# A change to a kernel

A Trainium2 kernel in raw Bass. Each change is traced through the code before it is run; then its result is given, and at the end why.

## The inputs

From the reference program:

~~~python
kernel_name = 'mk_adaln_d1_jaxref_r4_8c4e5a'
~~~

The reference program's inputs, by name, type and shape:

~~~text
L0_attn_x: float32 [8, 1024, 256]
L0_attn_Wq_w: float32 [256, 256]
L0_attn_Wq_b: float32 [256]
L0_attn_Wk_w: float32 [256, 256]
L0_attn_Wk_b: float32 [256]
L0_attn_Wv_w: float32 [256, 256]
L0_attn_Wv_b: float32 [256]
L0_attn_Wo_w: float32 [256, 256]
L0_attn_Wo_b: float32 [256]
L0_ffn_W_fc: float32 [1024, 256]
L0_ffn_W_proj: float32 [256, 1024]
L0_c: float32 [8, 256]
L0_wmod: float32 [256, 1536]
~~~

## The kernel

This version passes the check below. Parts that the changes do not touch are left out, as marked.

~~~python
from contextlib import ExitStack
import concourse.bass as bass
from concourse import mybir
F32 = mybir.dt.float32
BF16 = mybir.dt.bfloat16
ACT = mybir.ActivationFunctionType
ALU = mybir.AluOpType
AX_X = mybir.AxisListType.X
B, S, D, H, DK = 8, 1024, 256, 16, 16
FF = 4 * D
P = 128
NB = S // P
NT = D // P
NF = FF // P
QH = 4
NQ = H // QH
BANK = 512
HALF = 256
EPS = 1e-5
MASKED = -1e30
STEPS = 5
# ... lines 22 to 24 left out
KROWS = NPROD * DK
MROWS = 2 * NB
# ... lines 27 to 37 left out
    [(5, 640, 1024), (7, 896, 1024)],
]
NU = len(UNITS)
MIXED = 2
TRI = 3
NG = B * NQ
NUNIT = NG * NU
# ... lines 45 to 51 stand in the diff
        TILES += [[(_hh, 7, 0)], [(_hh, 6, 0), (_hh, 0, 896)], [(_hh, 5, 0), (_hh, 1, 768)], [(_hh, 4, 0), (_hh, 2, 640)]]
    TILES.append([(2 * _p, 3, 0), (2 * _p + 1, 3, 512)])
SLOTS = 40
SLOT_OF = {7: 0, 6: 8, 0: 15, 5: 16, 1: 22, 4: 24, 2: 29, 3: 32}
TILES_AT = {1: [0, 1, 2], 2: [3, 4, 5], 3: [6, 7, 8], 4: [9, 10, 11], 5: [12, 13, 14], 6: [15, 16, 17]}
TURN_AT = 7
OUT_AT = 7
FRONT = {(2, 1): ('T1', 0), (1, 0): ('T1', 1), (1, 1): ('T1', 2), (5, 0): ('T1', 3), (3, 1): ('QK', 0), (5, 1): ('QK', 1), (6, 0): ('QK', 2), (13, 0): ('QK', 3), (15, 0): ('QK', 4), (16, 1): ('QK', 5), (17, 0): ('QK', 6), (15, 1): ('V', 0), (19, 1): ('QK', 7), (24, 0): ('V', 1), (21, 1): ('V', 2), (29, 0): ('V', 3), (30, 0): ('BH', 0), (31, 0): ('BT', 0)}
BACK = {(8, 0): ('AT', 0), (8, 1): ('AT', 1), (9, 0): ('AT', 2), (12, 0): ('AT', 3), (10, 0): ('O', 0), (11, 0): ('O', 1), (12, 1): ('O', 2), (14, 0): ('O', 3), (18, 0): ('T2', 0), (18, 1): ('T2', 1), (20, 1): ('T2', 2), (24, 1): ('T2', 3), (19, 0): ('F1', 0), (20, 0): ('F1', 1), (21, 0): ('F1', 2), (23, 0): ('F1', 3), (26, 1): ('F1', 4), (27, 0): ('F1', 5), (27, 1): ('F1', 6), (28, 0): ('F1', 7), (32, 0): ('F1', 8), (32, 1): ('F1', 9), (33, 0): ('F1', 10), (35, 0): ('F1', 11), (38, 0): ('F1', 12), (39, 0): ('F1', 13), (40, 0): ('F1', 14), (40, 1): ('F1', 15)}
QUANTA = {22: (3, 1, 0, 0), 23: (0, 0, 1, 1), 25: (1, 0, 2, 0), 26: (0, 2, 3, 0), 28: (0, 1, 0, 1), 29: (1, 1, 1, 2), 31: (2, 1, 1, 2), 32: (1, 0, 1, 0), 34: (1, 1, 1, 0), 35: (0, 1, 1, 2), 37: (1, 1, 0, 1), 38: (2, 0, 3, 0), 41: (1, 2, 0, 2), 43: (2, 2, 0, 0), 44: (1, 0, 1, 1), 36: (0, 0, 0, 1), 42: (0, 0, 2, 0), 30: (0, 0, 1, 0), 24: (0, 0, 1, 1), 45: (0, 0, 0, 1), 40: (1, 0, 0, 0)}
# ... lines 62 to 71 left out
def backs(n):
    b = n // PERIOD
    return [(r, n - PERIOD * (r + 1)) for r in (b - 2, b - 1) if 0 <= r < B]
def placed(n):
    out = [None, None]
    b, at = divmod(n, PERIOD)
    for k in range(2):
        if b == 0 and (at, k) in FIRST:
            out[k] = FIRST[at, k]
        if 1 <= b < B - 1 and (at, k) in FRONT:
# ... lines 82 to 88 stand in the diff
    return out
# ... lines 90 to 95 stand in the diff
                out[place].append((r, no // (2 * NF), no // NF % 2, no % NF))
            at += count
    return out
def sums_ended(n, place):
    return [(r, c, i) for r, c, i, k in quanta(n)[place] if k == NF - 1]
CHUNK_END = [max(q for q in QUANTA if sum(sum(QUANTA[k]) for k in QUANTA if k < q) < 2 * NF * (c + 1)) for c in range(4)]
LN2_AT = {13: (0, 1), 14: (2, 3, 4, 5), 15: (6, 7)}
BACK_ENDED = [0]
for _n in range(LAST):
    BACK_ENDED.append(BACK_ENDED[-1] + sum(len(sums_ended(_n, _k)) for _k in range(4)))
PROLOGUE = [("T1", 0, n) for n in range(4)] + [("QK", 0, n) for n in range(8)] + [("V", 0, n) for n in range(4)]
PIECE_NO = {}
for _piece in PROLOGUE:
    PIECE_NO[_piece] = len(PIECE_NO)
for _n in range(LAST):
# ... lines 111 to 117 stand in the diff
    return [(g, k) for k in TILES_AT.get(n % NU, ())] if 0 <= n < NUNIT and g < NG else []
def turned_out(n):
    g = (n - OUT_AT) // NU - 1
    return g if n % NU == OUT_AT and 0 <= g < NG else None
RING_NO = {}
for _k in range(len(TILES)):
    RING_NO["m", 0, _k] = len(RING_NO)
for _n in range(LAST):
    if 0 <= _n - LAG_R < NUNIT:
        for _k in range(2):
            RING_NO["r", _n - LAG_R, _k] = len(RING_NO)
    for _g, _k in tiles_of(_n):
        RING_NO["m", _g, _k] = len(RING_NO)
    if turned_out(_n) is not None:
        RING_NO["o", turned_out(_n), 0] = len(RING_NO)
def turns(n):
    g = n // NU + 1
    return g if n % NU == TURN_AT and 0 <= n < NUNIT and g < NG else None
def mixed(n):
    return 0 <= n - LAG_P < NUNIT and (n - LAG_P) % NU == MIXED
def score_slots():
    out, held, at = {}, [None, None], 0
    steps = [[*PROLOGUE, ("turn", 0, 0)]]
    for n in range(LAST):
        p = placed(n)
        st = [("st", n, hh) for hh in range(QH)] if n < NUNIT else [None] * QH
# ... lines 144 to 149 stand in the diff
                out[item] = at, held[at]
                held[at] = item
                at = 1 - at
    return out
SCORE_SLOT = score_slots()
def columns(u):
    out, at = [], 0
    for strip in UNITS[u]:
        out.append((strip, at))
        at += strip[2] - strip[1]
    return out
C_ID, C_MQ, C_MT, C_SEL, C_DS, C_U, C_AB, C_OH = 0, 128, 256, 384, 390, 428, 444, 448
# ... lines 162 to 190 left out
def spike_levels():
    import numpy as np
    levels = []
# ... lines 194 to 200 left out
def build(nc, x, wqT, wkT, wvT, woT, bq, bk, bv, bo, wfcT, wprojT, cT, wmod, consts, out):
    gate_dram = nc.dram_tensor("gate_scratch", (B, 2 * D), F32).ap()
    part_dram = [nc.dram_tensor(f"{n}_parts", (2, D, NPROD, S), BF16).ap() for n in "qk"]
    levels = spike_levels()
    with ExitStack() as ctx:
        def sb(name, shape, dt=F32):
            return ctx.enter_context(nc.sbuf_tensor(name, shape, dt))
        def sem(name):
            return ctx.enter_context(nc.semaphore(name))
# ... lines 210 to 214 left out
        x_in = sb("x_in", [P, NB, D])
# ... lines 216 to 219 left out
        gT = sb("gT", [P, NF, HALF])
# ... lines 221 to 224 left out
        w_proj = sb("w_proj", [P, NF, D])
# ... lines 226 to 239 left out
        gates = sb("gates", [P, 2, D])
        modc = sb("modc", [P, 2, 2 * NT, B])
        ln_stats = sb("ln_stats", [P, NB, 6])
        mv1, mv2 = sb("mv1", [P, NB, 2]), sb("mv2", [P, NB, 2])
        rstd1, rstd2 = sb("rstd1", [P, NB]), sb("rstd2", [P, NB])
        ln_a = sb("ln_a", [P, NB])
        ln_b = sb("ln_b", [P, NB])
        eps = sb("eps", [P, 1])
# ... lines 248 to 256 left out
        ef = e[:, :, :, :].rearrange("p s h n -> p (s h n)")
# ... lines 258 to 273 left out
        ring = [ctx.enter_context(nc.psum_tensor(f"ring{i}", [P, 2 * BANK], F32)) for i in range(2)]
        score = [ctx.enter_context(nc.psum_tensor(f"score{i}", [P, BANK], F32)) for i in range(2)]
        sums = ctx.enter_context(nc.psum_tensor("sums", [P, BANK], F32))
        pv = ctx.enter_context(nc.psum_tensor("pv", [P, BANK], F32))
        consts_in, weights_in, ffn_in = sem("consts_in"), sem("weights_in"), sem("ffn_in")
        mod_exp, mod_own, silu, mod_product, gates_made, gates_stored, ready, onehot = (
            sem(n) for n in ("mod_exp", "mod_own", "silu", "mod_product", "gates_made", "gates_stored", "ready", "onehot"))
        mod_in, onehot_in = sem("mod_in"), sem("onehot_in")
        mixed_done = sem("mixed_done")
        st_ready, e1_done, piece_ready, piece_evac = (sem(n) for n in ("st_ready", "e1_done", "piece_ready", "piece_evac"))
        ring_ready, ring_free = sem("ring_ready"), sem("ring_free")
        d_ready, r_log, r_exp, r_newton, r_hi, r_rest, r_mid, rp_ready = (
            sem(n) for n in ("d_ready", "r_log", "r_exp", "r_newton", "r_hi", "r_rest", "r_mid", "rp_ready"))
        e2_done, pv_done, pv_evac, o_rec = (sem(n) for n in ("e2_done", "pv_done", "pv_evac", "o_rec"))
        max_done, max_hi, max_lo, turn_ready, turned, m_in = (
            sem(n) for n in ("max_done", "max_hi", "max_lo", "turn_ready", "turned", "m_in"))
# ... lines 290 to 296 stand in the diff
        x2_ready = sem("x2_ready")
        stats1_done, aggr1, log1, exp1_done, newton1 = (
            sem(n) for n in ("stats1_done", "aggr1", "log1", "exp1_done", "newton1"))
        stats2_done, aggr2, log2, exp2_done, newton2 = (
            sem(n) for n in ("stats2_done", "aggr2", "log2", "exp2_done", "newton2"))
        xn1 = [sem("xn1_first"), sem("xn1_second")]
        xn2 = [sem("xn2_first"), sem("xn2_second")]
# ... lines 304 to 321 stand in the diff
            x_rows = x.rearrange("b (t p) d -> p b t d", p=P)
            o_rows = out.rearrange("b (t p) d -> p b t d", p=P)
            gate_rows = gate_dram.rearrange("b (a n) -> b a n", a=2)
            def load_x(r):
                sp.dma_start(x_in[:, :, :], x_rows[:, r, :, :]).then_inc(xin_in, 16)
            def store_parts(r, n):
                no = QK_NO["QK", r, n]
                ot, t, half = n // 4, n // 2 % 2, n % 2
                sp.wait_ge(split_lo, no + 1)
                for at, copies, part, of in (QP, KP)[t]:
                    src = parts_of(no)[:, part:part + of, :]
                    if of < copies:
                        src = src.to_broadcast([P, copies, BANK])
                    sp.dma_start(part_dram[t][r % 2, P * ot:P * ot + P, at:at + copies, BANK * half:BANK * half + BANK],
                                 src).then_inc(stored[no % 2], 16)
            def load_stacks(g):
                b, f0 = g // NQ, QH * DK * (g % NQ)
                if g >= 2:
                    sp.wait_ge(st_ready, QH * NU * (g - 1))
                for par in range(2):
                    no = QK_NO["QK", b, 4 * (g % NQ // 2) + 2 + par]
                    sp.wait_ge(stored[no % 2], 48 * (no // 2 + 1))
# ... lines 344 to 354 left out
            own = slice(KROWS, KROWS + MROWS)
# ... lines 356 to 366 left out
            for pair in range(2):
                for stacked, dram in ((q_st, part_dram[0]), (k_st, part_dram[1])):
                    sp.dma_start(stacked[0:KROWS, 0, 2 * pair:2 * pair + 2, :],
                                 dram[0, 2 * DK * pair:2 * DK * pair + 2 * DK, :, :].rearrange("(h d) a n -> (d a) h n", h=2)).then_inc(first_stack[pair], 16)
            sp.wait_ge(gates_made, 1)
            sp.dma_start(gate_dram, gate_sb).then_inc(gates_stored, 16)
# ... lines 373 to 376 left out
            sp.dma_start(w_fc[:, :, :], wfcT.rearrange("(k p) n -> p k n", p=P)).then_inc(ffn_in, 16)
            sp.dma_start(w_proj[:, :, :], wprojT.rearrange("(f p) n -> p f n", p=P)).then_inc(ffn_in, 16)
            load_maxima(0)
            def step(n):
                b, s = divmod(n, PERIOD)
                if n < NUNIT and n % NU == 0 and n // NU + 1 < NG:
                    load_stacks(n // NU + 1)
                if n < NUNIT and s == 26 and b + 2 < B:
                    if b:
                        piece_full(sp, "T2", b - 1, 3)
                    piece_full(sp, "T1", b + 1, 3)
                    load_x(b + 2)
                for piece in placed(n - 1):
                    if piece and piece[0] == "QK":
                        store_parts(piece[1], piece[2])
# ... lines 392 to 398 stand in the diff
                    if q == max(4, CHUNK_END[3] + 4 - PERIOD):
                        if r:
# ... lines 401 to 418 stand in the diff
                slot, before = SCORE_SLOT[item]
                if before and before[0] == "st":
                    pe.wait_ge(e1_done, QH * before[1] + before[2] + 1)
                elif before and before[0] == "turn":
                    pe.wait_ge(turned, before[1] + 1)
                elif before:
                    piece_done(pe, *before)
                return score[slot][:, :]
            def ring_slot(*item):
                no = RING_NO[item]
                if no >= 2:
                    pe.wait_ge(ring_free, no - 1)
                return ring[no % 2]
            def turn(ps, src, n):
                half, ft = n // NT, n % NT
# ... lines 434 to 444 left out
            def piece(item):
                kind, r, n = item
                ps = score_bank(*item)
                if kind == "T1":
                    pe.wait_ge(xn1[n // NT], 4 * (r + 1))
                    mm = turn(ps, x_in, n)
                elif kind == "QK":
                    ot, t, half = n // 4, n // 2 % 2, n % 2
                    piece_done(pe, "T1", r, 2 * half + 1)
                    for k in range(NT):
                        mm = pe.matmul(ps, (w_q, w_k)[t][:, k, P * ot:P * ot + P], hT1[:, k, BANK * half:BANK * half + BANK],
                                       start=(k == 0), stop=(k == NT - 1))
                elif kind == "V":
                    piece_done(pe, "T1", r, 2 * (n // 2) + 1)
                    mm = tokens_by(ps, hT1, n, w_v)
                elif kind == "BH":
                    piece_done(pe, "V", r, 3)
                    for j in range(1, NB):
                        mm = pe.matmul(ps[own_rows, 0:H * VW], u_ind[:, NB - 1 - j:2 * NB - 1 - j], v1[:, r % 2, j, :, :].rearrange("p h c -> p (h c)"),
                                       start=(j == 1), stop=(j == NB - 1))
                elif kind == "BT":
                    piece_done(pe, "BH", r, 0)
                    for g in range(NQ):
                        mm = pe.transpose(ps[:, NB * g:NB * g + NB], suf_t[:, QH * g:QH * g + QH, :].rearrange("i h c -> i (h c)"), id_f[own_rows, own_rows])
                elif kind == "AT":
                    pe.wait_ge(ring_free, RING_NO["o", NQ * r + NQ - 1, 0] + 1)
                    mm = turn(ps, tok, n)
                elif kind == "O":
                    piece_done(pe, "AT", r, 2 * (n // 2) + 1)
                    mm = tokens_by(ps, hT2, n, w_o, b_out)
                elif kind == "T2":
                    pe.wait_ge(xn2[n // NT], 4 * (r + 1))
                    mm = turn(ps, x_in, n)
                elif kind == "F1":
                    c, pair = divmod(n, 4)
                    if r == 0 and n == 0:
                        pe.wait_ge(ffn_in, 32)
                    piece_done(pe, "T2", r, 2 * (c // 2) + 1)
                    for i in range(2):
                        for k in range(NT):
                            f = 2 * pair + i
                            mm = pe.matmul(ps[:, HALF * i:HALF * i + HALF], w_fc[:, k, P * f:P * f + P], hT2[:, k, HALF * c:HALF * c + HALF],
                                           start=(k == 0), stop=(k == NT - 1))
                mm.then_inc(piece_ready, 1)
# ... lines 489 to 499 left out
            def maxima(g, k):
# ... lines 501 to 505 left out
                for hh, i, off in TILES[k]:
                    q = q_st[0:KROWS, g % 2, hh, P * i:P * i + P]
                    c, end, diag = off, off + P * (i + 1), off + P * i
                    while c < end:
                        stop = min(end, (c // BANK + 1) * BANK)
                        own = c <= diag < stop
# ... lines 512 to 517 left out
            def turn_maxima(g):
                view = score_bank("turn", g, 0).bitcast(BF16)
                pe.wait_ge(max_lo, g + 1)
                for i in range(NB):
                    at = SLOT_OF[i]
# ... lines 523 to 549 left out
            def strip_products(m, strip, c, start):
                j, qa, qb = strip
                at = BANK * (qa // BANK)
# ... lines 553 to 574 left out
            def one_over_sums(m, pair):
                slot = ring_slot("r", m, pair)
                pe.wait_ge(rp_ready, m // TRI + 1)
                for c in range(2):
                    row = 2 * (m % TRI) + c
                    for i in range(2):
                        own = slice(32 * (2 * pair + i), 32 * (2 * pair + i) + 32)
# ... lines 582 to 590 left out
            def columns_of(m):
                for n in range(2 * NT):
                    at, col = B * n, 3 * D * m + P * n
# ... lines 594 to 620 left out
            def step(n):
                first, second = placed(n)
                single = quanta(n)
                tiles = tiles_of(n)
                places = {0: (), 1: (3,), 2: (0, 1), 3: (0, 1, 3), 4: (0, 1, 2, 3)}[len(tiles)]
                at = {place: tile for place, tile in zip(places, tiles)}
# ... lines 627 to 657 left out
                if n < NUNIT:
                    scores(n, 3)
                if 2 in at:
                    maxima(*at[2])
                if second:
                    piece(second)
                if 3 in at:
                    maxima(*at[3])
                if turned_out(n) is not None:
                    outputs(turned_out(n))
                for item in single[3]:
                    quantum(n, *item)
# ... lines 670 to 688 stand in the diff
                if kind == "T1":
                    modulate(ps, hT1, r, 0, n // NT, n % NT)
                elif kind == "QK":
                    no = QK_NO[item]
                    ot, t = n // 4, n // 2 % 2
                    if no >= 8:
                        act.wait_ge(split_lo, no - 1)
                        act.wait_ge(stored[no % 2], 48 * (no // 2))
                    act.activation(whole_of(no), ps, ACT.Identity, bias=b_qk[:, t, ot:ot + 1])
                    act.activation(parts_of(no)[:, 0, :], ps, ACT.Identity, bias=b_qk[:, t, ot:ot + 1]).then_inc(piece_evac, 1)
                elif kind == "V":
                    if r >= 2:
                        act.wait_ge(pv_done, blocks(PERIOD * (r - 1) + LAG_P - 1))
                    act.copy(v1[:, r % 2, 2 * n:2 * n + 2, :, 0:DK], ps.rearrange("p (i h d) -> p i h d", i=2, d=DK)).then_inc(piece_evac, 1)
                elif kind == "BH":
                    act.copy(suf_t[:, :, 0:VW], ps[own_rows, 0:H * VW].rearrange("i (h c) -> i h c", h=H)).then_inc(piece_evac, 1)
                elif kind == "BT":
                    if r >= 2:
                        act.wait_ge(pv_evac, 2 * NQ * (r - 1))
                    act.copy(suf[:, r % 2, :, :], ps[:, 0:NQ * NB].rearrange("p (g i) -> p g i", g=NQ)).then_inc(piece_evac, 1)
                elif kind == "AT":
                    act.copy(hT2[:, n % NT, BANK * (n // NT):BANK * (n // NT) + BANK], ps).then_inc(piece_evac, 1)
                elif kind == "T2":
# ... lines 712 to 718 stand in the diff
                    act.wait_ge(lif, counted(r, c))
                act.activation(n1[:, D * i:D * i + D], sums[:, HALF:HALF + D], ACT.Copy, scale=-1.0).then_inc(back_evac, 1)
            def take_turned(g):
                if g:
                    act.wait_ge(m_in, 16 * QH * g)
                act.wait_ge(turn_ready, g + 1)
                act.copy(m_sb[0:QH * MROWS, :], score[SCORE_SLOT["turn", g, 0][0]][:, :].bitcast(BF16)[0:QH * MROWS, :]).then_inc(turned, 1)
            def first_exp(n, hh):
                if hh == 0 and n >= ES:
                    act.wait_ge(pv_done, blocks(n))
                if hh == 0 and mixed(n):
                    act.wait_ge(mixed_done, (n - LAG_P) // NU + 1)
                act.wait_ge(st_ready, QH * n + hh + 1)
                act.activation(e[:, n % ES, hh, :], score[SCORE_SLOT["st", n, hh][0]][:, :], ACT.Exp, scale=DK ** -0.5).then_inc(e1_done, 1)
            def second_exp(m):
                act.wait_ge(ring_free, RING_NO["r", m, 1] + 1)
                v = e[:, m % ES, :, :]
                act.activation(v, v, ACT.Exp).then_inc(e2_done, 1)
            def sum_log(t):
# ... lines 738 to 740 left out
                act.activation(r_a[:, :], sums[:, 0:HALF], ACT.Ln).then_inc(r_log, 1)
# ... lines 742 to 759 left out
            def step(n):
# ... lines 761 to 784 left out
                if n < NUNIT:
# ... lines 786 to 788 left out
                if n < NUNIT:
                    first_exp(n, 3)
                if second:
                    take(second)
                for item in sums_ended(n, 3):
                    take_sum(*item)
                if s == 34 and b + 2 < B:
# ... lines 796 to 826 stand in the diff
                if k == 0 and g:
                    dve.wait_ge(turn_ready, g)
                hh, (local, shared) = TILES[k][0][0], divmod(k, 9)
                if shared < 8:
                    t = shared % 4
                    dve.tensor_reduce(negmax[:, hh, 8 * t:8 * t + 8], slot[:, :].rearrange("p (a n) -> p a n", n=P), AX_X, ALU.max,
                                      negate=True).then_inc(ring_free, 1)
                else:
                    dve.tensor_reduce(negmax[:, hh:hh + 2, 32:36], slot[:, :].rearrange("p (h a n) -> p h a n", h=2, n=P), AX_X, ALU.max,
                                      negate=True).then_inc(ring_free, 1)
            def split_maxima(g):
                hi, lo = (maxp[:, :, a, :].rearrange("p w h -> p h w") for a in range(2))
                dve.wait_ge(ring_free, RING_NO["m", g, len(TILES) - 1] + 1)
# ... lines 840 to 842 left out
            def times_inverse(m, pair):
# ... lines 844 to 846 left out
                dve.tensor_tensor(v, ring[no % 2][:, :].rearrange("p (i n) -> p i n", i=2), v, ALU.mult).then_inc(ring_free, 1)
            def invert(t):
                dve.wait_ge(r_exp, t + 1)
                dve.tensor_tensor(r_b[:, :], sums[:, 0:HALF], r_a[:, :], ALU.mult).then_inc(r_newton, 1)
# ... lines 851 to 864 left out
            def divide_outputs(g):
# ... lines 866 to 874 left out
                dve.tensor_tensor(tok[:, :, f0:f0 + QH * DK].rearrange("p i (h d) -> p i h d", d=DK),
                                  v[:, :, :, 0:DK], rc.unsqueeze(3).to_broadcast([P, NB, QH, DK]), ALU.mult).then_inc(ring_free, 1)
            def count_spikes(r, c, k):
                if k == 0:
                    dve.wait_ge(back_evac, 8 * r + 2 * c + 2)
                    dve.wait_ge(out_stored, 16 * (4 * r + c))
                    dve.tensor_scalar(acc[:, :], n1[:, :], -levels[0], None, ALU.is_lt).then_inc(lif, 1)
                else:
                    dve.wait_ge(lif, counted(r, c) + k)
                    dve.scalar_tensor_tensor(out=acc[:, :], in0=n1[:, :], scalar=-levels[k], in1=acc[:, :],
                                             op0=ALU.is_lt, op1=ALU.add).then_inc(lif, 1)
            def take_output(item):
                kind, r, n = item
                piece_full(dve, *item)
# ... lines 889 to 895 stand in the diff
                    dve.tensor_scalar(x_in[:, i, :], src[:, i, :], mv[:, i, 0:1], rstd[:, i:i + 1], ALU.subtract, ALU.mult).then_inc(done, 1)
            def split_first(n):
                no = QK_NO["QK", 0, n]
                f, p3 = whole_of(no), parts_of(no)
                piece_done(dve, "QK", 0, n)
                dve.tensor_tensor(p3[:, 1, :], f, p3[:, 0, :], ALU.subtract).then_inc(split_mid, 1)
# ... lines 902 to 905 left out
            dve.memset(eps[:, :], EPS)
            dve.memset(v1[:, :, :, :, DK:VW], 1.0)
            dve.wait_ge(xin_in, 16)
            for i in range(NB):
                ins = stats(x_in, ln_stats, i)
            ins.then_inc(stats1_done, 1)
# ... lines 912 to 916 left out
            dve.tensor_scalar(c_e, c_e, 1.0, None, ALU.add).then_inc(mod_own, 1)
# ... lines 918 to 963 left out
            def first_norm(n, r, k):
                if k in range(4):
# ... lines 966 to 968 left out
                    ins = stats(x_in, ln_stats, 2 * k + 1)
# ... lines 970 to 976 left out
            def step(n):
# ... lines 978 to 989 left out
                tiles = tiles_of(n)
                for g, k in tiles[:1]:
                    maxima(g, k)
                for g, k in tiles[1:]:
                    maxima(g, k)
                    if k == len(TILES) - 1:
                        split_maxima(g)
                if second and second[0] == "O":
                    take_output(second)
                if turned_out(n) is not None:
                    divide_outputs(turned_out(n))
                if b + 2 < B:
# ... lines 1002 to 1008 stand in the diff
                            dve.wait_ge(x2_ready, 4 * r + i // 2 + 1)
                            ins = stats(x_res, ln_stats, i)
                        if s == max(LN2_AT):
                            ins.then_inc(stats2_done, 1)
                            aggregate(r, stats2_done, ln_stats, mv2, ln_b, aggr2)
# ... lines 1014 to 1025 stand in the diff
                pool.wait_ge(own, 4 * r + 4)
                for i in tiles:
                    pool.tensor_scalar(x_in[:, i, :], src[:, i, :], mv[:, i, 0:1], rstd[:, i:i + 1], ALU.subtract, ALU.mult).then_inc(done, 1)
            def finish(item):
                kind, r, n = item
                if kind == "QK":
                    no = QK_NO[item]
                    f, p3 = whole_of(no), parts_of(no)
                    piece_done(pool, *item)
                    pool.tensor_tensor(p3[:, 1, :], f, p3[:, 0, :], ALU.subtract).then_inc(split_mid, 1)
                    pool.wait_ge(split_mid, no + 1)
# ... lines 1037 to 1043 stand in the diff
                    pool.tensor_tensor(xr, xr, x_in[:, 2 * n:2 * n + 2, :], ALU.add).then_inc(x2_ready, 1)
                elif kind == "F1":
                    piece_done(pool, *item)
                    v = gT[:, 2 * (n % 4):2 * (n % 4) + 2, :]
                    pool.tensor_tensor(v, v, v, ALU.mult).then_inc(squared, 1)
            def count_spikes(r, c, k):
                if k == 0:
                    pool.wait_ge(back_evac, 8 * r + 2 * c + 2)
                    if r or c:
                        pool.wait_ge(out_stored, 16 * (4 * r + c))
                    pool.tensor_scalar(acc[:, :], n1[:, :], -levels[k], None, ALU.is_lt).then_inc(lif, 1)
                else:
                    done = counted(r, c) + 2 * k
                    pool.wait_ge(lif, done - 1)
                    pool.tensor_scalar(below[:, :], n1[:, :], -levels[k], None, ALU.is_lt).then_inc(lif, 1)
                    pool.wait_ge(lif, done)
                    pool.tensor_tensor(acc[:, :], acc[:, :], below[:, :], ALU.add).then_inc(lif, 1)
            def split_inverses(t):
                part = r_p[:, t % 2, :]
                if t >= 2:
                    pool.wait_ge(ring_ready, RING_NO["r", TRI * (t - 1) - 1, 1] + 1)
                pool.wait_ge(r_newton, 2 * t + 2)
                pool.tensor_scalar(part, r_b[:, :], ab[:, 0:1], None, ALU.mult).then_inc(r_hi, 1)
                pool.wait_ge(r_hi, t + 1)
                pool.tensor_tensor(r_a[:, :], r_b[:, :], part, ALU.add).then_inc(r_rest, 1)
                pool.wait_ge(r_rest, t + 1)
                pool.tensor_scalar(part, r_a[:, :], ab[:, 1:2], None, ALU.mult).then_inc(r_mid, 1)
                pool.wait_ge(r_mid, t + 1)
                pool.tensor_tensor(part, r_a[:, :], part, ALU.add).then_inc(rp_ready, 1)
            pool.wait_ge(onehot_in, 16)
            pool.wait_ge(xn1[1], 4)
            for par in range(2):
                for hh in range(QH):
                    ins = pool.tensor_copy(k_st[KROWS:KROWS + MROWS, par, hh, :], c_sb[KROWS:KROWS + MROWS, C_OH:C_OH + S])
            ins.then_inc(onehot, 1)
# ... lines 1079 to 1082 left out
                finish(item)
            def step(n):
                b, s = divmod(n, PERIOD)
                t = n // TRI - 1
                if n % TRI == 0 and 0 <= t < NUNIT // TRI:
                    split_inverses(t)
                for item in placed(n):
# ... lines 1090 to 1107 stand in the diff
                            pool.tensor_tensor(a, a, x_res[:, 2 * c:2 * c + 2, :], ALU.add).then_inc(fin, 1)
                for r, k in ([(b + 2, s - 35)] if b + 2 < B else []) + ([(1, n - 5)] if b == 0 else []):
                    if k == 0:
# ... lines 1111 to 1116 stand in the diff
    from concourse.bass_utils import run_bass_kernel_spmd as _run
    nc = _bacc.Bacc("TRN2", target_bir_lowering=False, num_devices=1)
    i = {k: _np.asarray(v) for k, v in inputs.items()}
    c = i["L0_c"]
    arrays = {
        "x": i["L0_attn_x"],
# ... lines 1123 to 1125 left out
        "cT": c.T.reshape(NT, P, B).transpose(1, 0, 2).reshape(P, NT * B),
# ... lines 1127 to 1134 left out
~~~

## The check

Each version is built for the chip and then run in the instruction-level simulator with its race detector on. The run must end, and the outputs must be finite and agree with the reference within bounds. A version can fail by a data race, a semaphore race, a deadlock, NaN or inf, wrong values, a read of memory that it has not written, or a refusal by the build. The simulator fills memory that was never written with NaN and refuses most reads of bytes that still belong to an earlier tile.

## Change 1, to the kernel above

~~~diff
--- before.py
+++ after.py
@@ -45,7 +45,8 @@
 PERIOD = NQ * NU
 ES = 7
 LAG_R, LAG_E, LAG_P = 5, 6, 7
-LAST = NUNIT + 54
+LAST = NUNIT + 14
+LB = B - 1
 TILES = []
 for _p in range(2):
     for _hh in (2 * _p, 2 * _p + 1):
@@ -82,7 +83,7 @@
             kind, no = FRONT[at, k]
             out[k] = kind, b + 1, no
         for r, q in backs(n):
-            if (q, k) in BACK:
+            if (q, k) in BACK and (r < LB or BACK[q, k][0] in ("AT", "O")):
                 assert out[k] is None
                 kind, no = BACK[q, k]
                 out[k] = kind, r, no
@@ -90,6 +91,8 @@
 def quanta(n):
     out = [[], [], [], []]
     for r, q in backs(n):
+        if r == LB:
+            continue
         at = sum(sum(QUANTA[k]) for k in QUANTA if k < q)
         for place, count in enumerate(QUANTA.get(q, ())):
             for no in range(at, at + count):
@@ -111,7 +114,11 @@
     for _piece in placed(_n):
         if _piece:
             PIECE_NO[_piece] = len(PIECE_NO)
-EVAC_NO = {p: k for k, p in enumerate(p for p in PIECE_NO if p[0] != "O")}
+TAIL = [("T2", LB, 0), ("T2", LB, 1), *(("F1", LB, n) for n in range(4)), ("T2", LB, 2), ("T2", LB, 3), *(("F1", LB, n) for n in range(4, 16))]
+for _piece in TAIL:
+    PIECE_NO[_piece] = len(PIECE_NO)
+OWN_NO = {p: k for k, p in enumerate(p for p in PIECE_NO if p[0] == "O")}
+EVAC_NO = {p: k for k, p in enumerate(p for p in PIECE_NO if p not in OWN_NO)}
 QK_NO = {p: k for k, p in enumerate(sorted((p for p in PIECE_NO if p[0] == "QK"), key=PIECE_NO.get))}
 def tiles_of(n):
     g = n // NU + 1
@@ -144,6 +151,7 @@
         turn = ("turn", turns(n), 0) if turns(n) is not None else None
         begin = [p[0], st[0]] if mixed(n) else [st[0], p[0]]
         steps.append([*begin, st[1], turn, st[2], st[3], p[1]])
+    steps.append(TAIL)
     for order in steps:
         for item in order:
             if item is not None:
@@ -290,7 +298,7 @@
         stack = [sem("stack0"), sem("stack1")]
         split_mid, split_rest, split_lo = (sem(n) for n in ("split_mid", "split_rest", "split_lo"))
         stored = [sem("stored0"), sem("stored1")]
-        bias_step, o_evac = sem("bias_step"), sem("o_evac")
+        bias_step, own_evac = sem("bias_step"), sem("own_evac")
         xin_in, back_ready, cols_ready = (sem(n) for n in ("xin_in", "back_ready", "cols_ready"))
         gate_in = [sem("attention_gate_in"), sem("ffn_gate_in")]
         res_in = [sem(f"res{c}_in") for c in range(4)]
@@ -304,18 +312,29 @@
         squared, lif, fin, out_stored = (sem(n) for n in ("squared", "lif", "fin", "out_stored"))
         zeroed = sem("zeroed")
         first_stack = [sem("first_stack0"), sem("first_stack1")]
+        last_sum, last_step, last_fin, last_in, last_stored = (
+            sem(n) for n in ("last_sum", "last_step", "last_fin", "last_in", "last_stored"))
         back_sum, back_evac = sem("back_sum"), sem("back_evac")
+        def slot_of(k):
+            return ef[:, QH * BANK * k:QH * BANK * (k + 1)]
+        last_g = [slot_of(1 + c).rearrange("p (f n) -> p f n", f=NF) for c in range(4)]
+        last_x = slot_of(5).rearrange("p (i d) -> p i d", d=D)
+        last_acc = slot_of(6).rearrange("p (i d) -> p i d", d=D)
+        def last_bank(no):
+            return ring[no // 2 % 2][:, BANK * (no % 2):BANK * (no % 2) + D]
         def piece_done(eng, *piece):
-            if piece[0] == "O":
-                eng.wait_ge(o_evac, 4 * piece[1] + piece[2] + 1)
+            if piece in OWN_NO:
+                eng.wait_ge(own_evac, OWN_NO[piece] + 1)
             else:
                 eng.wait_ge(piece_evac, EVAC_NO[piece] + 1)
         def piece_full(eng, *piece):
             eng.wait_ge(piece_ready, PIECE_NO[piece] + 1)
         def blocks(n):
             return n - LAG_P + 1
+        def by_vector(r, c):
+            return r == B - 2 and CHUNK_END[c] + 1 >= PERIOD
         def counted(r, c):
-            return (2 * STEPS - 1) * (4 * r + c) if r < B - 1 else (2 * STEPS - 1) * 4 * r + STEPS * c
+            return sum(STEPS if by_vector(k // 4, k % 4) else 2 * STEPS - 1 for k in range(4 * r + c))
         block = ctx.enter_context(nc.Block())
         @block.sync
         def _(sp):
@@ -392,7 +411,7 @@
                 for r, q in backs(n):
                     if q == 4:
                         if r:
-                            sp.wait_ge(o_evac, 4 * r)
+                            piece_done(sp, "O", r - 1, 3)
                         else:
                             sp.wait_ge(gates_stored, 16)
                         sp.dma_start(gates[:, 0, :], gate_rows[r:r + 1, 0, :].to_broadcast([P, D])).then_inc(gate_in[0], 16)
@@ -401,18 +420,25 @@
                             sp.wait_ge(fin, 8 * r)
                         sp.dma_start(gates[:, 1, :], gate_rows[r:r + 1, 1, :].to_broadcast([P, D])).then_inc(gate_in[1], 16)
                     for c in range(4):
-                        if q == max(4, CHUNK_END[c] + 4 - PERIOD):
+                        if r < LB and q == max(4, CHUNK_END[c] + 4 - PERIOD):
                             if r:
                                 sp.wait_ge(fin, 8 * (r - 1) + 2 * c + 2)
                             sp.dma_start(x_res[:, 2 * c:2 * c + 2, :], x_rows[:, r, 2 * c:2 * c + 2, :]).then_inc(res_in[c], 16)
-                        if q == CHUNK_END[c] + 4:
+                        if r < LB and q == CHUNK_END[c] + 4:
                             sp.wait_ge(fin, 8 * r + 2 * c + 2)
                             sp.dma_start(o_rows[:, r, 2 * c:2 * c + 2, :], acc[:, :].rearrange("p (t d) -> p t d", t=2)).then_inc(out_stored, 16)
                 if turns(n) is not None:
                     load_maxima(turns(n))
             for n in range(LAST):
                 step(n)
-            sp.wait_ge(out_stored, 16 * 4 * B)
+                if n == NUNIT + 5:
+                    sp.wait_ge(pv_done, blocks(NUNIT - 3 + LAG_P))
+                    sp.dma_start(last_x, x_rows[:, LB, :, :]).then_inc(last_in, 16)
+            for no in range(NB):
+                sp.wait_ge(last_fin, 2 * no + 2)
+                sp.dma_start(o_rows[:, LB, no, :], last_acc[:, no, :]).then_inc(last_stored, 16)
+            sp.wait_ge(out_stored, 16 * 4 * LB)
+            sp.wait_ge(last_stored, 16 * NB)
         @block.tensor
         def _(pe):
             def score_bank(*item):
@@ -670,19 +696,39 @@
             pe.wait_ge(bias_step, 6)
             for n in range(LAST):
                 step(n)
+            def last_sums(c):
+                pe.wait_ge(squared, 16 * LB + 4 * c + 4)
+                for i in range(2):
+                    no = 2 * c + i
+                    if no >= 4:
+                        pe.wait_ge(last_step, STEPS * (no - 3))
+                    for f in range(NF):
+                        mm = pe.matmul(last_bank(no), last_g[c][:, f, P * i:P * i + P], w_proj[:, f, :], start=(f == 0), stop=(f == NF - 1))
+                    mm.then_inc(last_sum, 1)
+            pe.wait_ge(ring_free, len(RING_NO))
+            for item in TAIL[:12]:
+                piece(item)
+            last_sums(0)
+            for item in TAIL[12:16]:
+                piece(item)
+            last_sums(1)
+            for item in TAIL[16:]:
+                piece(item)
+            last_sums(2)
+            last_sums(3)
         @block.scalar
         def _(act):
-            def rstd_guess(r, aggr, logged, exped, mv, ln_a, rstd):
+            def rstd_guess(r, aggr, logged, exped, mv, ln_a, rstd, own=slice(0, NB)):
                 act.wait_ge(aggr, r + 1)
-                act.activation(ln_a[:, :], mv[:, :, 1], ACT.Ln, bias=eps[:, 0:1]).then_inc(logged, 1)
+                act.activation(ln_a[:, own], mv[:, own, 1], ACT.Ln, bias=eps[:, 0:1]).then_inc(logged, 1)
                 act.wait_ge(logged, r + 1)
-                act.activation(rstd[:, :], ln_a[:, :], ACT.Exp, scale=-0.5).then_inc(exped, 1)
+                act.activation(rstd[:, own], ln_a[:, own], ACT.Exp, scale=-0.5).then_inc(exped, 1)
             def modulate(ps, hT, r, m, half, ft):
                 act.activation(hT[:, ft, BANK * half:BANK * half + BANK], ps, ACT.Identity,
                                bias=modc[:, m, ft, r:r + 1], scale=modc[:, m, NT + ft, r:r + 1]).then_inc(piece_evac, 1)
             def take(item):
                 kind, r, n = item
-                if kind == "O":
+                if item in OWN_NO:
                     return
                 ps = score[SCORE_SLOT[item][0]][:, :]
                 piece_full(act, *item)
@@ -712,7 +758,8 @@
                     modulate(ps, hT2, r, 1, n // NT, n % NT)
                 elif kind == "F1":
                     pair = n % 4
-                    act.activation(gT[:, 2 * pair:2 * pair + 2, :], ps.rearrange("p (f n) -> p f n", f=2), ACT.Relu).then_inc(piece_evac, 1)
+                    g = last_g[n // 4] if r == LB else gT
+                    act.activation(g[:, 2 * pair:2 * pair + 2, :], ps.rearrange("p (f n) -> p f n", f=2), ACT.Relu).then_inc(piece_evac, 1)
             def take_sum(r, c, i):
                 act.wait_ge(back_sum, 8 * r + 2 * c + i + 1)
                 if i == 0 and (r or c):
@@ -796,31 +843,35 @@
                     rstd_guess(b + 2, aggr1, log1, exp1_done, mv1, ln_a, rstd1)
                 if n == 4:
                     rstd_guess(1, aggr1, log1, exp1_done, mv1, ln_a, rstd1)
-                if s == max(LN2_AT) + 1 and 0 < b <= B:
+                if s == max(LN2_AT) + 1 and 0 < b < B:
                     rstd_guess(b - 1, aggr2, log2, exp2_done, mv2, ln_a, rstd2)
             for n in range(LAST):
                 step(n)
+            for half in range(2):
+                rstd_guess(LB + half, aggr2, log2, exp2_done, mv2, ln_a, rstd2, slice(4 * half, 4 * half + 4))
+            for item in TAIL:
+                take(item)
         @block.vector
         def _(dve):
             def stats(src, to, i):
                 return dve.bn_stats(to[:, i, :], src[:, i, :])
-            def aggregate(r, done, to, mv, ln_b, aggr):
+            def aggregate(r, done, to, mv, ln_b, aggr, tiles=range(NB)):
                 dve.wait_ge(done, r + 1)
                 dve.memset(ln_b[:, :], 0.0)
-                for i in range(NB):
+                for i in tiles:
                     ins = dve.bn_aggr(mv[:, i, :], to[:, i, :])
                 ins.then_inc(aggr, 1)
-            def newton(r, aggr, exped, own, mv, ln_b, rstd):
+            def newton(r, aggr, exped, own, mv, ln_b, rstd, at=slice(0, NB)):
                 dve.wait_ge(aggr, r + 1)
                 dve.wait_ge(exped, r + 1)
-                dve.scalar_tensor_tensor(out=ln_b[:, :], in0=mv[:, :, 1], scalar=EPS, in1=rstd[:, :],
+                dve.scalar_tensor_tensor(out=ln_b[:, at], in0=mv[:, at, 1], scalar=EPS, in1=rstd[:, at],
                                          op0=ALU.add, op1=ALU.mult).then_inc(own, 1)
                 dve.wait_ge(own, 4 * r + 1)
-                dve.tensor_tensor(ln_b[:, :], ln_b[:, :], rstd[:, :], ALU.mult).then_inc(own, 1)
+                dve.tensor_tensor(ln_b[:, at], ln_b[:, at], rstd[:, at], ALU.mult).then_inc(own, 1)
                 dve.wait_ge(own, 4 * r + 2)
-                dve.tensor_scalar(ln_b[:, :], ln_b[:, :], -0.5, 1.5, ALU.mult, ALU.add).then_inc(own, 1)
+                dve.tensor_scalar(ln_b[:, at], ln_b[:, at], -0.5, 1.5, ALU.mult, ALU.add).then_inc(own, 1)
                 dve.wait_ge(own, 4 * r + 3)
-                dve.tensor_tensor(rstd[:, :], ln_b[:, :], rstd[:, :], ALU.mult).then_inc(own, 1)
+                dve.tensor_tensor(rstd[:, at], ln_b[:, at], rstd[:, at], ALU.mult).then_inc(own, 1)
             def maxima(g, k):
                 slot = ring[RING_NO["m", g, k] % 2]
                 dve.wait_ge(ring_ready, RING_NO["m", g, k] + 1)
@@ -889,7 +940,37 @@
                 dve.wait_ge(gate_in[0], 16 * (r + 1))
                 ps = score[SCORE_SLOT[item][0]][:, :]
                 dve.tensor_tensor(x_in[:, 2 * n:2 * n + 2, :], ps.rearrange("p (i d) -> p i d", i=2),
-                                  gates[:, 0:1, :].to_broadcast([P, 2, D]), ALU.mult).then_inc(o_evac, 1)
+                                  gates[:, 0:1, :].to_broadcast([P, 2, D]), ALU.mult).then_inc(own_evac, 1)
+                if r == LB:
+                    xr = last_x[:, 2 * n:2 * n + 2, :]
+                    dve.wait_ge(last_in, 16)
+                    piece_done(dve, *item)
+                    dve.tensor_tensor(xr, xr, x_in[:, 2 * n:2 * n + 2, :], ALU.add).then_inc(x2_ready, 1)
+            def last_norm(half):
+                own = slice(4 * half, 4 * half + 4)
+                for i in range(4 * half, 4 * half + 4):
+                    dve.wait_ge(x2_ready, 4 * LB + i // 2 + 1)
+                    ins = stats(last_x, ln_stats, i)
+                ins.then_inc(stats2_done, 1)
+                aggregate(LB + half, stats2_done, ln_stats, mv2, ln_b, aggr2, range(4 * half, 4 * half + 4))
+                newton(LB + half, aggr2, exp2_done, newton2, mv2, ln_b, rstd2, own)
+                normalise(LB + half, range(4 * half, 4 * half + 4), last_x, mv2, rstd2, newton2, xn2[half])
+            def last_square(n):
+                c, pair = divmod(n, 4)
+                piece_done(dve, "F1", LB, n)
+                v = last_g[c][:, 2 * pair:2 * pair + 2, :]
+                dve.tensor_tensor(v, v, v, ALU.mult).then_inc(squared, 1)
+            def last_spikes(no):
+                ps, a = last_bank(no), last_acc[:, no, :]
+                dve.wait_ge(last_sum, no + 1)
+                dve.tensor_scalar(a, ps, levels[0], None, ALU.is_gt).then_inc(last_step, 1)
+                for k in range(1, STEPS):
+                    dve.wait_ge(last_step, STEPS * no + k)
+                    dve.scalar_tensor_tensor(out=a, in0=ps, scalar=levels[k], in1=a, op0=ALU.is_gt, op1=ALU.add).then_inc(last_step, 1)
+                dve.wait_ge(last_step, STEPS * no + STEPS)
+                dve.tensor_tensor(a, a, gates[:, 1, :], ALU.mult).then_inc(last_fin, 1)
+                dve.wait_ge(last_fin, 2 * no + 1)
+                dve.tensor_tensor(a, a, last_x[:, no, :], ALU.add).then_inc(last_fin, 1)
             def normalise(r, tiles, src, mv, rstd, own, done):
                 dve.wait_ge(own, 4 * r + 4)
                 for i in tiles:
@@ -1002,7 +1083,7 @@
                     first_norm(n, b + 2, {28: 0, 29: 1, 30: 2, 31: 3, 33: 4, 35: 5}.get(s))
                 if b == 0:
                     first_norm(n, 1, s)
-                if 0 < b <= B:
+                if 0 < b < B:
                     r = b - 1
                     if s in LN2_AT:
                         for i in LN2_AT[s]:
@@ -1014,12 +1095,25 @@
                     if s == max(LN2_AT) + 2:
                         newton(r, aggr2, exp2_done, newton2, mv2, ln_b, rstd2)
                         normalise(r, range(4), x_res, mv2, rstd2, newton2, xn2[0])
-                for c in range(4):
-                    for k in range(STEPS):
-                        if n - PERIOD * B == CHUNK_END[c] + 1 + k // 2:
-                            count_spikes(B - 1, c, k)
+                for r, q in backs(n):
+                    for c in range(4):
+                        for k in range(STEPS):
+                            if by_vector(r, c) and q == CHUNK_END[c] + 1 + k // 2:
+                                count_spikes(r, c, k)
+                if placed(n)[0] == ("O", LB, 1):
+                    last_norm(0)
             for n in range(LAST):
                 step(n)
+            last_norm(1)
+            for n in range(8):
+                last_square(n)
+            dve.wait_ge(back_ready, B)
+            for c in range(4):
+                for i in range(2):
+                    last_spikes(2 * c + i)
+                if c < 2:
+                    for n in range(8 + 4 * c, 12 + 4 * c):
+                        last_square(n)
         @block.gpsimd
         def _(pool):
             def normalise(r, tiles, src, mv, rstd, own, done):
@@ -1037,7 +1131,7 @@
                     pool.tensor_tensor(f, f, p3[:, 0, :], ALU.subtract).then_inc(split_rest, 1)
                     pool.wait_ge(split_rest, no + 1)
                     pool.tensor_tensor(p3[:, 2, :], f, p3[:, 1, :], ALU.subtract).then_inc(split_lo, 1)
-                elif kind == "O":
+                elif kind == "O" and r < LB:
                     piece_done(pool, *item)
                     pool.wait_ge(res_in[n], 16 * (r + 1))
                     xr = x_res[:, 2 * n:2 * n + 2, :]
@@ -1090,18 +1184,18 @@
                     if item:
                         finish(item)
                 for r, q in backs(n):
-                    if q == CHUNK_END[0] - 4:
+                    if r < LB and q == CHUNK_END[0] - 4:
                         pool.wait_ge(gate_in[1], 16 * (r + 1))
                         pool.tensor_scalar(gates[:, 1, :], gates[:, 1, :], 0.2, None, ALU.mult).then_inc(back_ready, 1)
-                    if q == max(LN2_AT) + 2:
+                    if r < LB and q == max(LN2_AT) + 2:
                         normalise(r, range(4, NB), x_res, mv2, rstd2, newton2, xn2[1])
                     for c in range(4):
                         for k in range(STEPS):
-                            if r < B - 1 and q == CHUNK_END[c] + 1 + k // 2:
+                            if r < LB and not by_vector(r, c) and q == CHUNK_END[c] + 1 + k // 2:
                                 count_spikes(r, c, k)
-                        if q == CHUNK_END[c] + 3:
+                        if r < LB and q == CHUNK_END[c] + 3:
                             a = acc[:, :].rearrange("p (i d) -> p i d", i=2)
-                            pool.wait_ge(lif, counted(r, c) + (STEPS if r == B - 1 else 2 * STEPS - 1))
+                            pool.wait_ge(lif, counted(r, c + 1))
                             pool.wait_ge(back_ready, r + 1)
                             pool.tensor_tensor(a, a, gates[:, 1:2, :].to_broadcast([P, 2, D]), ALU.mult).then_inc(fin, 1)
                             pool.wait_ge(fin, 8 * r + 2 * c + 1)
@@ -1111,6 +1205,8 @@
                         normalise(r, range(4, NB), x_in, mv1, rstd1, newton1, xn1[1])
             for n in range(LAST):
                 step(n)
+            pool.wait_ge(gate_in[1], 16 * B)
+            pool.tensor_scalar(gates[:, 1, :], gates[:, 1, :], 0.2, None, ALU.mult).then_inc(back_ready, 1)
 def kernel(**inputs):
     import numpy as _np
     import concourse.bacc as _bacc
~~~

### Trace

1. Hunks in order.
- Constants: `LAST = NUNIT + 14` (was 54), `LB = B - 1`.
- `placed`: for r == LB only "AT" and "O" pieces stay in the step loop.
- `quanta`: skips r == LB.
- `TAIL`, `OWN_NO`, `EVAC_NO`: T2 and F1 pieces of batch 7 are numbered after the loop; "O" pieces are counted by `OWN_NO`.
- `score_slots`: `steps.append(TAIL)`.
- Semaphores: `own_evac` replaces `o_evac`; `last_sum`, `last_step`, `last_fin`, `last_in`, `last_stored` are new. Views `last_g`, `last_x`, `last_acc` over `ef`; `last_bank` over `ring`; `by_vector`, `counted`.
- sync: guards `r < LB`, load of `last_x`, stores from `last_acc`.
- tensor: `last_sums` and the TAIL pieces. scalar: halved `rstd_guess`, TAIL takes.
- vector: sliced LN helpers, residual add, `last_norm`, `last_square`, `last_spikes`, `count_spikes` for `by_vector`.
- gpsimd: guards, and a final scale of `gates[:, 1, :]`.

2. Real numbers. The causal strips have 1024+896+...+128 = 4608 columns per head, and each unit is 512 wide (the printed unit `(5, 640, 1024), (7, 896, 1024)` is 384+128). So NU = 9, which agrees with `s == 35` and `TILES_AT` keys up to 6. PERIOD = 36, NUNIT = 8·36 = 288. LAST = 302, and the last step is n = 301. For r = 7, `backs` gives q = n - 288, so q runs from 0 to 13.

3. CHUNK_END. The running sum of QUANTA reaches 16 at q = 26, 32 at q = 32, 48 at q = 38 and 64 at q = 45. So CHUNK_END = [26, 32, 38, 45]. Batch 6 has q = n - 252, at most 49. Its last store is at q = 45+4 = 49, n = 301. That is inside the loop, so `out_stored` reaches 16·28 = 16·4·LB.

4. Does the FFN gate of batch 7 still load? `if q == max(4, CHUNK_END[3] + 4 - PERIOD)` is q = 13, n = 301. sync waits `fin` ≥ 56; batch 6's last fin comes at pool n = 252+48 = 300. The load runs, `gate_in[1]` reaches 128, pool scales it and `back_ready` reaches 7+1 = 8 = B. This closes.

5. Do all "AT" and "O" pieces of batch 7 fall in the loop? `BACK` holds `(8, 0): ('AT', 0), (8, 1): ('AT', 1), (9, 0): ('AT', 2), (12, 0): ('AT', 3)`, all with q ≤ 13. The outputs are `(10, 0): ('O', 0), (11, 0): ('O', 1), (12, 1): ('O', 2), (14, 0): ('O', 3)`. O 3 needs q = 14, n = 302. `for n in range(LAST)` ends at 301. So `placed` never returns ("O", 7, 3) on any engine.

6. Does `TAIL` carry it instead? `TAIL` lists T2 0..3 and F1 0..15 of LB, and no "O". PIECE_NO and OWN_NO are filled from PROLOGUE, `placed(_n)` for n < LAST, and TAIL. The piece has no number and no matmul.

7. Would Python fail first with a KeyError? Users of O numbers are sync's `piece_done(sp, "O", r - 1, 3)` with r at most 7, so batch 6 at most, and `take_output`, pool's `finish` and PE's `score_bank`, which only see placed O pieces. `last_norm` names `x2_ready` counts, not the piece. No printed line looks up ("O", 7, 3), so the build goes on.

8. The consequence on vector. `take_output` for LB increments x2_ready once per O piece: n = 298, 299 and 300 for O 0, 1 and 2. Pool's increments are now under `elif kind == "O" and r < LB`, giving 4·7 = 28. The total is 28+3 = 31. `last_norm(0)` at ("O", LB, 1) waits 29 and 30: met. After the loop, `last_norm(1)` waits `4 * LB + i // 2 + 1`: i = 4, 5 give 31, met; i = 6 gives 28+3+1 = 32. No other printed increment of `x2_ready` exists, so vector stops there for ever.

9. What follows: `xn2[1]` stays at 28, PE's T2 2 waits 32, `last_square` never starts, sync's `last_fin` wait for tile 0 never passes, and the run cannot end. The first half alone cannot reach the output, because `last_norm(1)` precedes every `last_square`.

10. Could unseen lines rescue it? Lines 62 to 71 are left out and include FIRST; `FIRST` applies only to b == 0. Whether they also edit BACK cannot be read, but as printed the dictionary holds O 3 at 14.

11. Could a race strike earlier? The `last_x` load: `pv_done` ≥ blocks(292) = 286, so units 0..285 are done; slot 5's last unit is 285 (285 mod 7 = 5). Closed by that wait. Slots 1..4 (units 281..284) are written by scalar after `piece_ready` of TAIL pieces that PE issues after the pv products, and the Trainium skill's TensorE page says matmuls complete in program order. Slot 6 (unit 286) is written after `last_sum`, also later on PE.

12. `last_bank` uses the ring after `pe.wait_ge(ring_free, len(RING_NO))`, and is not reached for the spikes anyway. The dtype of `e` is in left-out lines; nothing is concluded on it.

13. `lif` changes from pool to vector for batch 6. `by_vector(6, 2)` holds because 39 ≥ 36, and c = 3 gives 46; c = 0, 1 give 27 and 33. counted(6,2) = 234, counted(6,3) = 239, counted(6,4) = 244. Vector's first write waits `out_stored` 16·26, which follows pool's fin of chunk 1 and so all earlier lif counts. Chunk 3 waits 16·27; that store is at sync n = 294, before vector's n = 298. No cycle and no mixed increments.

14. LN counts: stats2_done gets 7, then 8 and 9; `aggregate(LB + half)` waits 8 and 9; newton2 waits 4·7+1 to 4·8+4. These agree, apart from the half that never starts.

15. Weighing: the missing ("O", 7, 3) is certain on every schedule, because `(14, 0)` lies at step `NUNIT + 14`, one past the last step. No earlier fault was found in the printed lines. The forecast is a deadlock.

Verdict before the run: it deadlocks (chance of passing: 6 in 100).

### Result

The version deadlocked.

~~~text
DeadlockException: Deadlock detected!
simulate(): machine quiescent with 24 timeline(s) still parked — deadlock:
  core 0 I-19657: parked on SemWait { wait: SyncWait { sync_type: semaphore, id: 117, ant_name: Some("piece_evac"), wait_mode: sem_ge_imm, wait_value: Some(317), wait_reg: None }, receive_overhead_ns: 12 }
  core 0 I-24655: parked on SemWait { wait: SyncWait { sync_type: semaphore, id: 163, ant_name: Some("aggr2"), wait_mode: sem_ge_imm, wait_value: Some(9), wait_reg: None }, receive_overhead_ns: 8 }
  core 0 I-28654: parked on SemWait { wait: SyncWait { sync_type: semaphore, id: 156, ant_name: Some("x2_ready"), wait_mode: sem_ge_imm, wait_value: Some(32), wait_reg: None }, receive_overhead_ns: 7 }
[cut]
~~~

## Trying a fix

Steps 5 and 8 found this. `x2_ready` waits for 32 in `last_norm(1)`; `aggr2` 9 is scalar's second `rstd_guess`; `piece_evac` 317 fits `score_bank` for F1 0 awaiting T2 0. ("O", 7, 3) must be placed; extending `LAST` leaves other batches' schedules alone. The message is cut.

~~~diff
--- before.py
+++ after.py
@@ -46,5 +46,5 @@
 ES = 7
 LAG_R, LAG_E, LAG_P = 5, 6, 7
-LAST = NUNIT + 14
+LAST = NUNIT + 15
 LB = B - 1
 TILES = []
~~~

Step 302 now places O 3 on every engine: `PIECE_NO` numbers it before `TAIL`, PE computes it, and vector raises `x2_ready` to 32. Batch 6 at q = 50 has no printed work, so no count shifts. In the tail, squares, ring banks and `last_step` waits form no cycle by the printed lines. The risk is a race or wrong value in the tail, which the deadlock kept from running, or a left-out line tied to `LAST`. Chance of passing: 82 in 100.

The patched version passed the check.

The pass confirms that the missing O piece was the whole fault: the last batch's tail now finishes with correct values, though the patched version was not run on a chip. The patch cures it and gives up nothing of the change beyond one more loop step. Moving `(14, 0): ('O', 3)` to a free place after AT 3 and before q = 14, or adding the piece at the head of `TAIL` with its vector call before `last_norm(1)`, may also serve. Neither was run: the first alters the other batches' schedules, and the second touches more lines.

## Why change 1 failed

The rule is the code's arithmetic: a `wait_ge` above the total of all increments never passes. Before the change, `LAST = NUNIT + 54` carried batch 7 to q = 53, so every entry of `BACK`, (14, 0) included, lay inside the loop and pool raised `x2_ready` four times per batch. A chip would hang too; the Trainium skill's hang page lists unsatisfiable semaphore waits as a usual cause.

The trace in hindsight. Steps 5 and 8 decided it. Step 9 is false on where the tensor queue stops: "PE's T2 2 waits 32". That queue stops earlier, at F1 0, because Scalar parks before any TAIL take; step 9 misses that link. Steps 10 and 12 touched left-out lines and drew nothing from them. The first result settles step 7's doubt, since the build finished and the simulator ran, and step 10's, since no unseen line supplied the missing piece. The pass of the patched version bears out steps 4 and 11 to 14 as far as the check sees: no second fault stood behind the deadlock.

To carry over. When a software-pipelined loop is shortened and its remainder moved to a tail, list the last batch's pieces from the schedule table and check that each offset lies inside the new bound or in the tail, then total each semaphore against its largest wait.
